# A change to a kernel

A Trainium2 kernel in Tile for eight cores. Each change is traced through the code before it is run; then its result is given, and at the end why.

## The inputs

From the reference program:

~~~python
kernel_name = 'mk_prb_d1_jaxref_r8_989fe9'
_drawn_inputs = setup_float32
def setup_float32(seed: int=0):
    np.random.seed(seed)
    _w = jnp.asarray
    def _L0_attn_setup():
        import jax, jax.numpy as jnp
        import numpy as np
        H = 16
        TOPK_RATIO = 0.05
        LN_EPS = 1e-05
        def _layernorm(t, gamma, beta):
            mu = t.mean(-1, keepdims=True)
            var = t.var(-1, keepdims=True)
            return (t - mu) * jax.lax.rsqrt(var + LN_EPS) * gamma + beta
        key = jax.random.key(0)
        ks = jax.random.split(key, 4)
        B, N, C = (2, 256, 128)
        x = jax.random.normal(ks[0], (B, N, C), dtype=jnp.float32)
        Wqkv = jax.random.normal(ks[1], (3 * C, C), dtype=jnp.float32) * (1.0 / np.sqrt(C))
        Wproj = jax.random.normal(ks[2], (C, C), dtype=jnp.float32) * (1.0 / np.sqrt(C))
        return {'x': x, 'Wqkv': Wqkv, 'bqkv': jnp.zeros((3 * C,), jnp.float32), 'q_gamma': jnp.ones((C // H,), jnp.float32), 'q_beta': jnp.zeros((C // H,), jnp.float32), 'k_gamma': jnp.ones((C // H,), jnp.float32), 'k_beta': jnp.zeros((C // H,), jnp.float32), 'alpha': jnp.full((H,), 0.5, jnp.float32), 'Wproj': Wproj, 'bproj': jnp.zeros((C,), jnp.float32)}
    _L0_attn_in = _L0_attn_setup()
    def _L0_ffn_setup():
        import jax, jax.numpy as jnp
        import numpy as np
        NUM_OPS, B, T, D = (8, 8, 64, 128)
        key = jax.random.key(0)
        k1, k2, k3, k4 = jax.random.split(key, 4)
        x = jax.random.normal(k1, (B, T, D), dtype=jnp.float32)
        W = jax.random.normal(k2, (NUM_OPS, D, D), dtype=jnp.float32) * 0.02
        b = jnp.zeros((NUM_OPS, D), dtype=jnp.float32)
        logits = 0.001 * jax.random.normal(k3, (NUM_OPS,), dtype=jnp.float32)
        u = jax.random.uniform(k4, (NUM_OPS,), dtype=jnp.float32, minval=1e-06, maxval=1.0 - 1e-06)
        return {'x': x, 'W': W, 'b': b, 'logits': logits, 'u': u}
    _L0_ffn_in = _L0_ffn_setup()
    _d = {'L0_attn_x': _L0_attn_in['x'], 'L0_attn_Wqkv': _L0_attn_in['Wqkv'], 'L0_attn_bqkv': _L0_attn_in['bqkv'], 'L0_attn_q_gamma': _L0_attn_in['q_gamma'], 'L0_attn_q_beta': _L0_attn_in['q_beta'], 'L0_attn_k_gamma': _L0_attn_in['k_gamma'], 'L0_attn_k_beta': _L0_attn_in['k_beta'], 'L0_attn_alpha': _L0_attn_in['alpha'], 'L0_attn_Wproj': _L0_attn_in['Wproj'], 'L0_attn_bproj': _L0_attn_in['bproj'], 'L0_ffn_W': _L0_ffn_in['W'], 'L0_ffn_b': _L0_ffn_in['b'], 'L0_ffn_logits': _L0_ffn_in['logits'], 'L0_ffn_u': _L0_ffn_in['u']}
    _x0 = _d['L0_attn_x']
    _d['L0_attn_x'] = jax.random.normal(jax.random.fold_in(jax.random.key(0), 1), (32, 256, 128), dtype=_x0.dtype)
    del _x0
    return _d
def setup_float32(seed=0):
    import zlib
    import numpy as np
    out = dict(_drawn_inputs(seed))
    spreads = {'L0_attn_bqkv': (0.0, 0.1),
     'L0_attn_q_gamma': (1.0, 0.2),
     'L0_attn_q_beta': (0.0, 0.1),
     'L0_attn_k_gamma': (1.0, 0.2),
     'L0_attn_k_beta': (0.0, 0.8),
     'L0_attn_alpha': (0.5, 0.6),
     'L0_attn_bproj': (0.0, 0.1),
     'L0_ffn_b': (0.0, 0.1)}
    factors = {}
    for name, (base, spread) in spreads.items():
        noise = np.random.default_rng([zlib.crc32(name.encode()), seed]).standard_normal(out[name].shape)
        drawn = base * np.exp(spread * noise) if base else spread * noise
        out[name] = jnp.asarray(drawn.astype(out[name].dtype))
    for name, factor in factors.items():
        out[name] = (out[name] * factor).astype(out[name].dtype)
    return out
def setup_inputs():
    return {k: jnp.asarray(v).astype(jnp.bfloat16) for k, v in setup_float32(0).items()}
~~~

## The kernel

This version passes the check below.

~~~python
import numpy as np
import ml_dtypes
import concourse.bass as bass
from concourse import mybir
F32, F16, BF16 = mybir.dt.float32, mybir.dt.float16, mybir.dt.bfloat16
ALU = mybir.AluOpType
AF = mybir.ActivationFunctionType
AX = mybir.AxisListType
NB = 4
SCALE = 1.0 / float(np.sqrt(8.0))
EPS = 1e-5
def input_shard_spec():
    return {"L0_attn_x": (("core_a", "core_b", "hbm"), None, None)}
def kernel(tc, ins, outs):
    nc = tc.nc
    V, A, G, T, S = nc.vector, nc.scalar, nc.gpsimd, nc.tensor, nc.sync
    x, out = ins["L0_attn_x"], outs[0]
    blk = (np.arange(128)[:, None] // 8 == np.arange(128)[None, :] // 8).astype(np.float32)
    eye = np.eye(128, dtype=np.float32)
    c16 = nc.inline_tensor(np.concatenate([eye, eye - blk / 8, blk], 1).astype(np.float16), name="c16")
    c32 = nc.inline_tensor((blk / 8).astype(np.float32), name="c32")
    pad = np.zeros((128, 2, 4, 32), np.float32)
    for j in range(4):
        pad[:, 0, j, 8 * j:8 * j + 8] = 1.0
        pad[:, 1, j, 8 * j:8 * j + 8] = 2e-8
    cbf = nc.inline_tensor(pad.reshape(128, 256).astype(ml_dtypes.bfloat16), name="cbf")
    io8 = nc.inline_tensor(np.tile(np.arange(8, dtype=np.float32), (128, 1)), name="io8")
    def dram_ap(t, off, ap):
        base = t[tuple(slice(None) for _ in t.shape)]
        return bass.AP(base.tensor, base.offset + off, ap)
    with (
        tc.sbuf_pool(name="const", bufs=1) as cp,
        tc.sbuf_pool(name="batch", bufs=2) as bp,
        tc.sbuf_pool(name="work", bufs=4) as wp,
        tc.psum_pool(name="ps", bufs=1) as pp,
    ):
        A.preload_act_table_set("natural_log_exp_and_others")
        xts = []
        for b in range(NB):
            xt = cp.tile([128, 2, 128], BF16, name=f"xt{b}")
            xts.append(xt)
        S.dma_start(out=xts[0][:], in_=x[0].rearrange("(p t) c -> p t c", t=2))
        k16 = cp.tile([128, 3, 128], F16, name="k16")
        A.dma_start(out=k16[:], in_=c16[:, :].rearrange("p (a b) -> p a b", a=3))
        ident, cmat, bmask = k16[:, 0, :], k16[:, 1, :], k16[:, 2, :]
        wq = cp.tile([128, 3, 128], BF16, name="wq")
        S.dma_start(out=wq[:], in_=ins["L0_attn_Wqkv"].rearrange("(s o) c -> o s c", s=3))
        bavg = cp.tile([128, 128], F32, name="bavg")
        A.dma_start(out=bavg[:], in_=c32[:, :])
        bqk = cp.tile([128, 2], BF16, name="bqk")
        S.dma_start(out=bqk[:], in_=dram_ap(ins["L0_attn_bqkv"], 0, [[1, 128], [128, 2]]))
        gbb = cp.tile([128, 4], BF16, name="gbb")
        for i, nm in enumerate(("L0_attn_q_gamma", "L0_attn_k_gamma", "L0_attn_q_beta", "L0_attn_k_beta")):
            (S if i % 2 else A).dma_start(out=gbb[:, i:i + 1], in_=dram_ap(ins[nm], 0, [[0, 16], [1, 8], [1, 1]]))
        for b in range(1, NB):
            S.dma_start(out=xts[b][:], in_=x[b].rearrange("(p t) c -> p t c", t=2))
        onesp = cp.tile([128, 2, 4, 32], BF16, name="onesp")
        S.dma_start(out=onesp[:], in_=cbf[:, :].rearrange("p (a j c) -> p a j c", a=2, j=4))
        bv = cp.tile([128, 128], BF16, name="bv")
        S.dma_start(out=bv[:], in_=dram_ap(ins["L0_attn_bqkv"], 256, [[0, 128], [1, 128]]))
        wp_ = cp.tile([128, 128], BF16, name="wp_")
        S.dma_start(out=wp_[:], in_=ins["L0_attn_Wproj"][:, :])
        wb = cp.tile([128, 8, 256], BF16, name="wb")
        S.dma_start(out=wb[:, :, 0:128], in_=ins["L0_ffn_W"].rearrange("n d e -> d n e"))
        A.dma_start(out=wb[:, :, 128:256], in_=dram_ap(ins["L0_ffn_b"], 0, [[0, 128], [128, 8], [1, 128]]))
        bpr = cp.tile([128, 128], BF16, name="bpr")
        S.dma_start(out=bpr[:], in_=dram_ap(ins["L0_attn_bproj"], 0, [[0, 128], [1, 128]]))
        alb = cp.tile([128, 1], BF16, name="alb")
        A.dma_start(out=alb[:], in_=dram_ap(ins["L0_attn_alpha"], 0, [[1, 16], [0, 8], [1, 1]]))
        lu = cp.tile([128, 2, 8], BF16, name="lu")
        S.dma_start(out=lu[:, 0, :], in_=dram_ap(ins["L0_ffn_logits"], 0, [[0, 128], [1, 8]]))
        A.dma_start(out=lu[:, 1, :], in_=dram_ap(ins["L0_ffn_u"], 0, [[0, 128], [1, 8]]))
        iota = cp.tile([128, 8], F32, name="iota")
        A.dma_start(out=iota[:], in_=io8[:, :])
        epst = cp.tile([128, 1], F32, name="epst")
        V.memset(epst[:], EPS)
        gb = cp.tile([128, 4], F32, name="gb")
        V.tensor_copy(gb[:], gbb[:])
        KP = [cp.tile([128, 4, 256], F16, name=f"KP{b}") for b in range(NB)]
        QP = [cp.tile([128, 4, 256], F16, name=f"QP{b}") for b in range(NB)]
        for b in range(NB):
            G.memset(KP[b][:], 1.0)
        QTM = [cp.tile([128, 2, 4, 4, 32], F16, name=f"QTM{b}") for b in range(2)]
        VP = [cp.tile([128, 2, 16, 32], BF16, name=f"VP{b}") for b in range(2)]
        VS = [cp.tile([128, 2, 132], BF16, name=f"VS{b}") for b in range(2)]
        for b in range(2):
            G.memset(QTM[b][:], 0.0)
            G.memset(VP[b][:], 0.0)
            G.memset(VS[b][:], 1.0)
        pw = pp.tile([128, 512], F32, name="ms", tag="ms", bufs=2)
        T.matmul(pw[:, 0:128], lhsT=wq[:, 0, :], rhs=cmat, start=True, stop=True)
        T.matmul(pw[:, 128:256], lhsT=wq[:, 1, :], rhs=cmat, start=True, stop=True)
        T.matmul(pw[:, 256:384], lhsT=wq[:, 2, :], rhs=ident, start=True, stop=True)
        T.matmul(pw[:, 384:386], lhsT=cmat, rhs=bqk[:], start=True, stop=True)
        wqk = cp.tile([128, 256], F16, name="wqk")
        A.copy(out=wqk[:], in_=pw[:, 0:256])
        wv = cp.tile([128, 128], BF16, name="wv")
        A.copy(out=wv[:], in_=pw[:, 256:384])
        bqc = cp.tile([128, 2], F32, name="bqc")
        A.copy(out=bqc[:], in_=pw[:, 384:386])
        late = {}
        def late_consts():
            pw2 = pp.tile([128, 512], F32, name="ms", tag="ms", bufs=2)
            T.matmul(pw2[:, 0:128], lhsT=wp_[:], rhs=ident, start=True, stop=True)
            wpt = cp.tile([128, 128], BF16, name="wpt")
            A.copy(out=wpt[:], in_=pw2[:, 0:128])
            al = cp.tile([128, 6], F32, name="al")
            A.activation(al[:, 0:1], alb[:], AF.Abs)
            A.activation(al[:, 1:2], al[:, 0:1], AF.Exp, scale=-1.0)
            A.activation(al[:, 2:3], alb[:], AF.Sign)
            V.tensor_scalar(al[:, 1:2], al[:, 1:2], 1.0, None, op0=ALU.add)
            V.reciprocal(al[:, 3:4], al[:, 1:2])
            V.tensor_scalar(al[:, 3:4], al[:, 3:4], -0.5, None, op0=ALU.add)
            V.tensor_tensor(al[:, 3:4], al[:, 3:4], al[:, 2:3], op=ALU.mult)
            V.tensor_scalar(al[:, 4:5], al[:, 3:4], 0.5, None, op0=ALU.add)
            V.tensor_scalar(al[:, 5:6], al[:, 3:4], -1.0, 0.5, op0=ALU.mult, op1=ALU.add)
            lm = cp.tile([128, 8], F32, name="lm")
            V.max(out=lm[:], in_=lu[:, 0, :])
            el = cp.tile([128, 8], F32, name="el")
            A.activation(el[:], lu[:, 0, :], AF.Exp, bias=lm[:, 0:1], scale=-1.0)
            lnu = cp.tile([128, 8], F32, name="lnu")
            A.activation(lnu[:], lu[:, 1, :], AF.Ln)
            sc = cp.tile([128, 8], F32, name="sc")
            V.tensor_tensor(sc[:], el[:], lnu[:], op=ALU.mult)
            sm = cp.tile([128, 8], F32, name="sm")
            V.max(out=sm[:], in_=sc[:])
            si = cp.tile([128, 8], mybir.dt.uint32, name="si")
            V.max_index(out=si[:], in_max=sm[:], in_values=sc[:])
            sif = cp.tile([128, 1], F32, name="sif")
            V.tensor_copy(sif[:], si[:, 0:1])
            oh = cp.tile([128, 8], F32, name="oh")
            V.tensor_scalar(oh[:], iota[:], sif[:], None, op0=ALU.is_equal)
            wsel = cp.tile([128, 256], F32, name="wsel")
            wtmp = cp.tile([128, 256], F32, name="wtmp")
            G.tensor_scalar(wsel[:], wb[:, 0, :], oh[:, 0:1], 1.0, op0=ALU.mult, op1=ALU.mult)
            for i in range(1, 8):
                G.tensor_scalar(wtmp[:], wb[:, i, :], oh[:, i:i + 1], 1.0, op0=ALU.mult, op1=ALU.mult)
                G.tensor_tensor(wsel[:], wsel[:], wtmp[:], op=ALU.add)
            wf = cp.tile([128, 128], BF16, name="wf")
            G.tensor_copy(wf[:], wsel[:, 0:128])
            bsum = cp.tile([128, 128], F32, name="bsum")
            G.tensor_tensor(bsum[:], wsel[:, 128:256], bpr[:], op=ALU.add)
            late.update(wpt=wpt, wf=wf, bsum=bsum, a=al[:, 4:5], na=al[:, 5:6])
        st = {}
        def prologue(b):
            xt = xts[b]
            bs = bp.tile([128, 2, 6], F32, name="bs")
            mv = bp.tile([128, 2, 2], F32, name="mv")
            for t in range(2):
                V.bn_stats(out=bs[:, t, :], in_=xt[:, t, :])
                V.bn_aggr(out=mv[:, t, :], in_=bs[:, t, :])
            rs = bp.tile([128, 2], F32, name="rs")
            A.activation(rs[:], mv[:, :, 1], AF.Ln, bias=epst[:])
            A.activation(rs[:], rs[:], AF.Exp, scale=-0.5)
            nm = bp.tile([128, 2], F32, name="nm")
            V.scalar_tensor_tensor(nm[:], mv[:, :, 0], -1.0, rs[:], op0=ALU.mult, op1=ALU.mult)
            xn = bp.tile([128, 2, 128], F16, name="xn")
            pt = pp.tile([128, 2, 128], F16, name="pt", tag="ms", bufs=2)
            xnT = bp.tile([128, 256], F16, name="xnT")
            for t in range(2):
                V.tensor_scalar(xn[:, t, :], xt[:, t, :], rs[:, t:t + 1], nm[:, t:t + 1], op0=ALU.mult, op1=ALU.add)
                T.transpose(pt[:, t, :], xn[:, t, :], ident)
            A.copy(out=xnT[:], in_=pt[:])
            pq = pp.tile([128, 2, 256], F32, name="pq", tag="ms", bufs=2)
            for i in range(2):
                T.matmul(pq[:, i, :], lhsT=wqk[:, 128 * i:128 * i + 128], rhs=xnT[:], start=True, stop=True)
            sq = bp.tile([128, 2, 256], F32, name="sq")
            for i in range(2):
                A.activation(sq[:, i, :], pq[:, i, :], AF.Square, bias=bqc[:, i:i + 1])
            pv = pp.tile([128, 2, 256], F32, name="pv", tag="ms", bufs=2)
            T.matmul(pv[:], lhsT=bavg[:], rhs=sq[:], start=True, stop=True)
            rq = bp.tile([128, 2, 256], F32, name="rq")
            A.activation(rq[:], pv[:], AF.Ln, bias=epst[:])
            A.activation(rq[:], rq[:], AF.Exp, scale=-0.5)
            qn = bp.tile([128, 2, 256], F32, name="qn")
            qk = bp.tile([128, 2, 256], F16, name="qk")
            for i in range(2):
                V.scalar_tensor_tensor(qn[:, i, :], pq[:, i, :], bqc[:, i:i + 1], rq[:, i, :], op0=ALU.add, op1=ALU.mult)
                G.tensor_scalar(qk[:, i, :], qn[:, i, :], gb[:, i:i + 1], gb[:, 2 + i:3 + i], op0=ALU.mult, op1=ALU.add)
                dst = (QP if i == 0 else KP)[b]
                for g in range(4):
                    for j in range(4):
                        (S if j % 2 else A).dma_start(out=dst[32 * g:32 * g + 8, j, :], in_=qk[32 * g + 8 * j:32 * g + 8 * j + 8, i, :])
            ptk = pp.tile([128, 2, 2, 128], F16, name="ptk", tag="ms", bufs=2)
            for t in range(2):
                for i in range(2):
                    T.transpose(ptk[:, t, i, :], qk[:, i, 128 * t:128 * t + 128], ident)
            qtm = QTM[b % 2]
            for t in range(2):
                A.copy(out=qtm[:, t, :, :, 0:8].rearrange("p j g d -> p g j d"),
                       in_=ptk[:, t, 0, :].rearrange("p (g j d) -> p g j d", g=4, j=4))
            mx = bp.tile([128, 64], F32, name="mx")
            tk = ptk[:].rearrange("p t i (h d) -> p (t i h) d", d=8)
            V.tensor_reduce(mx[:], tk, axis=AX.X, op=ALU.max)
            ls = bp.tile([128, 64, 8], F16, name="ls")
            V.tensor_tensor(ls[:], tk, mx[:].unsqueeze(2).to_broadcast([128, 64, 8]), op=ALU.subtract)
            ex = bp.tile([128, 2, 2, 128], F16, name="ex")
            A.activation(ex[:], ls[:].rearrange("p (t i h) d -> p t i (h d)", t=2, i=2), AF.Exp)
            sk = bp.tile([128, 2, 16], F32, name="sk")
            V.tensor_reduce(sk[:], ex[:, :, 1, :].rearrange("p t (h d) -> p t h d", d=8), axis=AX.X, op=ALU.add)
            V.reciprocal(sk[:], sk[:])
            kf = bp.tile([128, 2, 16, 8], F16, name="kf")
            for t in range(2):
                G.tensor_tensor(kf[:, t], ex[:, t, 1, :].rearrange("p (h d) -> p h d", d=8),
                                sk[:, t, :].unsqueeze(2).to_broadcast([128, 16, 8]), op=ALU.mult)
            pvv = pp.tile([128, 2, 128], F32, name="pvv", tag="ms", bufs=2)
            for t in range(2):
                T.matmul(pvv[:, t, :], lhsT=xnT[:, 128 * t:128 * t + 128], rhs=wv[:], start=True, stop=True)
            vs, vp = VS[b % 2], VP[b % 2]
            for t in range(2):
                V.tensor_tensor(vs[:, t, 0:128], pvv[:, t, :], bv[:], op=ALU.add)
                a = vp[:, t]
                dst = bass.AP(a.tensor, a.offset, [list(a.ap[0]), [128, 4], [40, 4], [1, 8]])
                G.tensor_copy(dst, vs[:, t, 0:128].rearrange("p (g j d) -> p g j d", g=4, j=4))
            pkv = pp.tile([128, 132], F32, name="pkv", tag="ms", bufs=2)
            for t in range(2):
                T.matmul(pkv[:, 0:129], lhsT=kf[:, t].rearrange("p h d -> p (h d)"), rhs=vs[:, t, 0:129], start=(t == 0), stop=(t == 1))
            kvb = bp.tile([128, 128], BF16, name="kvb")
            V.tensor_tensor(kvb[:], pkv[:, 0:128], bmask, op=ALU.mult)
            ks = bp.tile([128, 1], F32, name="ks")
            V.tensor_scalar(ks[:], pkv[:, 128:129], 1e-6, None, op0=ALU.add)
            ksb = bp.tile([128, 128], F16, name="ksb")
            V.tensor_scalar(ksb[:], bmask, ks[:], None, op0=ALU.mult)
            pe = pp.tile([128, 2, 128], F16, name="pe", tag="ms", bufs=2)
            for t in range(2):
                T.transpose(pe[:, t, :], ex[:, t, 0, :], ident)
            eqT = bp.tile([128, 256], F16, name="eqT")
            A.copy(out=eqT[:], in_=pe[:])
            pl = pp.tile([128, 2, 256], F32, name="pl", tag="ms", bufs=2)
            T.matmul(pl[:, 0, :], lhsT=kvb[:], rhs=eqT[:], start=True, stop=True)
            T.matmul(pl[:, 1, :], lhsT=ksb[:], rhs=eqT[:], start=True, stop=True)
            rl = bp.tile([128, 256], F32, name="rl")
            A.activation(rl[:], pl[:, 1, :], AF.Ln)
            A.activation(rl[:], rl[:], AF.Exp, scale=-1.0)
            ol = bp.tile([128, 256], F32, name="ol")
            V.scalar_tensor_tensor(ol[:], pl[:, 0, :], late["na"], rl[:], op0=ALU.mult, op1=ALU.mult)
            xr = bp.tile([128, 2, 128], F32, name="xr")
            for t in range(2):
                G.tensor_tensor(xr[:, t, :], xt[:, t, :], late["bsum"][:], op=ALU.add)
            st[b] = dict(xnT=xnT, ol=ol, xr=xr, vp=vp)
        def unit(b, j):
            qp, kp, qtm = QP[b], KP[b], QTM[b % 2]
            m8 = wp.tile([128, 2, 4, 16], F32, name="m8")
            for g in range(4):
                ps = pp.tile([128, 2, 256], F32, name="sc", tag="sc", bufs=3)
                s2 = wp.tile([128, 2, 256], F32, name="s2")
                for t in range(2):
                    T.matmul(ps[:, t, :], lhsT=qp[32 * g:32 * g + 8, j, 128 * t:128 * t + 128],
                             rhs=kp[32 * g:32 * g + 8, j, :], start=True, stop=True)
                for t in range(2):
                    V.max(out=m8[:, t, g, 0:8], in_=ps[:, t, :])
                for t in range(2):
                    V.match_replace(out=s2[:, t, :], in_to_replace=m8[:, t, g, 0:8], in_values=ps[:, t, :], imm_value=-3.0e38)
                for t in range(2):
                    V.max(out=m8[:, t, g, 8:16], in_=s2[:, t, :])
            v1, v12, v13 = m8[:, :, :, 0], m8[:, :, :, 11], m8[:, :, :, 12]
            q8 = qtm[:, :, j, :, 8]
            q9 = qtm[:, :, j, :, 9]
            q10 = qtm[:, :, j, :, 10]
            mg = wp.tile([128, 2, 4], F32, name="mg")
            A.activation(mg[:], v1, AF.Abs, scale=4e-6)
            G.tensor_scalar(q8, v1, -1.0, 1.0, op0=ALU.mult, op1=ALU.mult)
            u = wp.tile([128, 2, 4], F32, name="u")
            G.tensor_tensor(u[:], v12, v13, op=ALU.add)
            G.tensor_scalar(u[:], u[:], -0.5, 0.0, op0=ALU.mult, op1=ALU.add)
            G.tensor_tensor(u[:], u[:], mg[:], op=ALU.add)
            G.tensor_tensor(u[:], u[:], q8, op=ALU.subtract)
            G.tensor_copy(q9, u[:])
            G.tensor_tensor(q10, u[:], q9, op=ALU.subtract)
            pqa = pp.tile([128, 2, 128], F16, name="pqa", tag="ms", bufs=2)
            for t in range(2):
                T.transpose(pqa[:, t, :], qtm[:, t, j].rearrange("p g r -> p (g r)"), ident)
            qa = wp.tile([128, 256], F16, name="qa", bufs=2)
            A.copy(out=qa[:], in_=pqa[:])
            if j == 0:
                st[b]["av"] = pp.tile([128, 2, 256], F32, name="av", tag="av", bufs=1)
            av = st[b]["av"]
            es = []
            for g in range(4):
                pE = pp.tile([128, 2, 256], F32, name="st", tag="st", bufs=2)
                for mh in range(2):
                    T.matmul(pE[:, mh, :], lhsT=kp[32 * g:32 * g + 9, j, 128 * mh:128 * mh + 128],
                             rhs=qa[32 * g:32 * g + 9, :], start=True, stop=True)
                e = wp.tile([128, 2, 256], F16, name="e", bufs=8)
                A.activation(e[:], pE[:], AF.Exp, scale=SCALE)
                pT = pp.tile([128, 2, 256], F32, name="st", tag="st", bufs=2)
                for mh in range(2):
                    T.matmul(pT[:, mh, :], lhsT=kp[32 * g:32 * g + 11, j, 128 * mh:128 * mh + 128],
                             rhs=qa[32 * g:32 * g + 11, :], start=True, stop=True)
                sg = wp.tile([128, 2, 256], F16, name="sg", bufs=6)
                A.activation(sg[:], pT[:], AF.Sign)
                em = wp.tile([128, 2, 256], F16, name="em", bufs=8)
                G.tensor_tensor(em[:], e[:], sg[:], op=ALU.mult)
                es.append((e, em))
            for mh in range(2):
                for (which, src, slot) in (("v", 0, 0), ("v", 1, 0), ("o", 0, 1), ("o", 1, 1), ("z", 0, 1)):
                    for g in range(4):
                        h = 4 * g + j
                        lhsT = st[b]["vp"][:, mh, h, :] if which == "v" else onesp[:, 0 if which == "o" else 1, j, :]
                        first = j == 0 and mh == 0 and which == "v" and src == 0
                        last = j == 3 and mh == 1 and (which, src) in (("v", 1), ("z", 0))
                        T.matmul(av[32 * g:32 * g + 32, slot, :], lhsT=lhsT, rhs=es[g][src][:, mh, :],
                                 start=first, stop=last, skip_group_check=True)
        def epilogue(b):
            s = st[b]
            av = s["av"]
            rd = bp.tile([128, 256], F32, name="rd")
            A.activation(rd[:], av[:, 1, :], AF.Ln)
            A.activation(rd[:], rd[:], AF.Exp, scale=-1.0)
            o1 = bp.tile([128, 256], F32, name="o1")
            V.scalar_tensor_tensor(o1[:], av[:, 0, :], late["a"], rd[:], op0=ALU.mult, op1=ALU.mult)
            oT = bp.tile([128, 256], BF16, name="oT")
            G.tensor_tensor(oT[:], o1[:], s["ol"][:], op=ALU.add)
            pf = pp.tile([128, 2, 128], F32, name="pf", tag="ms", bufs=2)
            for t in range(2):
                T.matmul(pf[:, t, :], lhsT=s["xnT"][:, 128 * t:128 * t + 128], rhs=late["wf"][:], start=True, stop=False)
                T.matmul(pf[:, t, :], lhsT=oT[:, 128 * t:128 * t + 128], rhs=late["wpt"][:], start=False, stop=True)
            fin = bp.tile([128, 2, 128], BF16, name="fin")
            V.tensor_tensor(fin[:], pf[:], s["xr"][:], op=ALU.add)
            every = cp.tile([128, 8, 256], BF16, name=f"every{b}")
            with tc.collective(replica_groups=[list(range(8))], shared_outs=[every[:]], sems=1) as cc:
                (recv,) = cc.sems
                cc.remote_dma_broadcast_einops(every[:], fin[:].rearrange("p t c -> p (t c)"), remote_sem=recv, repeat="R p f -> S p R f")
                cc.wait_inc(recv, 16, acquire=[every[:]])
            S.dma_start(out=out.rearrange("(r b) (p t) c -> b p r (t c)", b=NB, t=2)[b], in_=every[:])
        late_consts()
        prologue(0)
        for b in range(NB):
            unit(b, 0)
            unit(b, 1)
            if b + 1 < NB:
                prologue(b + 1)
            unit(b, 2)
            unit(b, 3)
            epilogue(b)
~~~

## The check

Each version is built for the chip and then run in the instruction-level simulator with its race detector on. The run must end, and the outputs must be finite and agree with the reference within bounds. A version can fail by a data race, a semaphore race, a deadlock, NaN or inf, wrong values, a read of memory that it has not written, or a refusal by the build. The simulator fills memory that was never written with NaN and refuses most reads of bytes that still belong to an earlier tile. Tile gives a tile its slot at its first write; tiles of one tag take their slots in the order in which the code first writes them, while other ready work may be reordered; a deadlock over slots is found when the kernel is built. The race detector takes semaphore waits and drains, with what follows from them, as order. Queue order serves between TensorE's matmuls and transposes, except in the row-tile case below; on another engine it does not order a compute instruction's write after an earlier compute instruction's read, whatever the distance. It also counts as data races, when nothing orders them, two engines on one PSUM bank and 32-partition quadrant, reads included; two matmuls from different row tiles of one tiling mode into one bank and quadrant; and two Pool instructions in which different Q7 cores both read or both write the same 16 partitions, the cores being counted from each operand's start partition. A wait on an engine's compute instruction covers its earlier compute instructions. Most reads of SBUF or PSUM bytes last written under another tensor's name are refused, padding included.

## Change 1, to the kernel above

~~~diff
--- before.py
+++ after.py
@@ -104,22 +104,27 @@
             T.matmul(pw2[:, 0:128], lhsT=wp_[:], rhs=ident, start=True, stop=True)
             wpt = cp.tile([128, 128], BF16, name="wpt")
             A.copy(out=wpt[:], in_=pw2[:, 0:128])
+            yield
             al = cp.tile([128, 6], F32, name="al")
             A.activation(al[:, 0:1], alb[:], AF.Abs)
             A.activation(al[:, 1:2], al[:, 0:1], AF.Exp, scale=-1.0)
             A.activation(al[:, 2:3], alb[:], AF.Sign)
+            yield
             V.tensor_scalar(al[:, 1:2], al[:, 1:2], 1.0, None, op0=ALU.add)
             V.reciprocal(al[:, 3:4], al[:, 1:2])
             V.tensor_scalar(al[:, 3:4], al[:, 3:4], -0.5, None, op0=ALU.add)
             V.tensor_tensor(al[:, 3:4], al[:, 3:4], al[:, 2:3], op=ALU.mult)
             V.tensor_scalar(al[:, 4:5], al[:, 3:4], 0.5, None, op0=ALU.add)
             V.tensor_scalar(al[:, 5:6], al[:, 3:4], -1.0, 0.5, op0=ALU.mult, op1=ALU.add)
+            late.update(wpt=wpt, a=al[:, 4:5], na=al[:, 5:6])
+            yield
             lm = cp.tile([128, 8], F32, name="lm")
             V.max(out=lm[:], in_=lu[:, 0, :])
             el = cp.tile([128, 8], F32, name="el")
             A.activation(el[:], lu[:, 0, :], AF.Exp, bias=lm[:, 0:1], scale=-1.0)
             lnu = cp.tile([128, 8], F32, name="lnu")
             A.activation(lnu[:], lu[:, 1, :], AF.Ln)
+            yield
             sc = cp.tile([128, 8], F32, name="sc")
             V.tensor_tensor(sc[:], el[:], lnu[:], op=ALU.mult)
             sm = cp.tile([128, 8], F32, name="sm")
@@ -130,61 +135,77 @@
             V.tensor_copy(sif[:], si[:, 0:1])
             oh = cp.tile([128, 8], F32, name="oh")
             V.tensor_scalar(oh[:], iota[:], sif[:], None, op0=ALU.is_equal)
+            yield
             wsel = cp.tile([128, 256], F32, name="wsel")
             wtmp = cp.tile([128, 256], F32, name="wtmp")
             G.tensor_scalar(wsel[:], wb[:, 0, :], oh[:, 0:1], 1.0, op0=ALU.mult, op1=ALU.mult)
             for i in range(1, 8):
+                yield
                 G.tensor_scalar(wtmp[:], wb[:, i, :], oh[:, i:i + 1], 1.0, op0=ALU.mult, op1=ALU.mult)
                 G.tensor_tensor(wsel[:], wsel[:], wtmp[:], op=ALU.add)
             wf = cp.tile([128, 128], BF16, name="wf")
             G.tensor_copy(wf[:], wsel[:, 0:128])
             bsum = cp.tile([128, 128], F32, name="bsum")
             G.tensor_tensor(bsum[:], wsel[:, 128:256], bpr[:], op=ALU.add)
-            late.update(wpt=wpt, wf=wf, bsum=bsum, a=al[:, 4:5], na=al[:, 5:6])
+            late.update(wf=wf, bsum=bsum)
         st = {}
+        every = [cp.tile([128, 8, 256], BF16, name=f"every{b}") for b in range(NB)]
         def prologue(b):
+            s = st[b] = {}
             xt = xts[b]
             bs = bp.tile([128, 2, 6], F32, name="bs")
             mv = bp.tile([128, 2, 2], F32, name="mv")
             for t in range(2):
                 V.bn_stats(out=bs[:, t, :], in_=xt[:, t, :])
+            for t in range(2):
                 V.bn_aggr(out=mv[:, t, :], in_=bs[:, t, :])
+            yield
             rs = bp.tile([128, 2], F32, name="rs")
             A.activation(rs[:], mv[:, :, 1], AF.Ln, bias=epst[:])
             A.activation(rs[:], rs[:], AF.Exp, scale=-0.5)
+            yield
             nm = bp.tile([128, 2], F32, name="nm")
             V.scalar_tensor_tensor(nm[:], mv[:, :, 0], -1.0, rs[:], op0=ALU.mult, op1=ALU.mult)
             xn = bp.tile([128, 2, 128], F16, name="xn")
+            for t in range(2):
+                V.tensor_scalar(xn[:, t, :], xt[:, t, :], rs[:, t:t + 1], nm[:, t:t + 1], op0=ALU.mult, op1=ALU.add)
+            yield
             pt = pp.tile([128, 2, 128], F16, name="pt", tag="ms", bufs=2)
-            xnT = bp.tile([128, 256], F16, name="xnT")
-            for t in range(2):
-                V.tensor_scalar(xn[:, t, :], xt[:, t, :], rs[:, t:t + 1], nm[:, t:t + 1], op0=ALU.mult, op1=ALU.add)
+            xnT = s["xnT"] = bp.tile([128, 256], F16, name="xnT")
+            for t in range(2):
                 T.transpose(pt[:, t, :], xn[:, t, :], ident)
             A.copy(out=xnT[:], in_=pt[:])
+            yield
             pq = pp.tile([128, 2, 256], F32, name="pq", tag="ms", bufs=2)
             for i in range(2):
                 T.matmul(pq[:, i, :], lhsT=wqk[:, 128 * i:128 * i + 128], rhs=xnT[:], start=True, stop=True)
             sq = bp.tile([128, 2, 256], F32, name="sq")
             for i in range(2):
                 A.activation(sq[:, i, :], pq[:, i, :], AF.Square, bias=bqc[:, i:i + 1])
+            yield
             pv = pp.tile([128, 2, 256], F32, name="pv", tag="ms", bufs=2)
             T.matmul(pv[:], lhsT=bavg[:], rhs=sq[:], start=True, stop=True)
             rq = bp.tile([128, 2, 256], F32, name="rq")
             A.activation(rq[:], pv[:], AF.Ln, bias=epst[:])
             A.activation(rq[:], rq[:], AF.Exp, scale=-0.5)
+            yield
             qn = bp.tile([128, 2, 256], F32, name="qn")
             qk = bp.tile([128, 2, 256], F16, name="qk")
             for i in range(2):
                 V.scalar_tensor_tensor(qn[:, i, :], pq[:, i, :], bqc[:, i:i + 1], rq[:, i, :], op0=ALU.add, op1=ALU.mult)
                 G.tensor_scalar(qk[:, i, :], qn[:, i, :], gb[:, i:i + 1], gb[:, 2 + i:3 + i], op0=ALU.mult, op1=ALU.add)
-                dst = (QP if i == 0 else KP)[b]
+            yield
+            for j in range(4):
                 for g in range(4):
-                    for j in range(4):
-                        (S if j % 2 else A).dma_start(out=dst[32 * g:32 * g + 8, j, :], in_=qk[32 * g + 8 * j:32 * g + 8 * j + 8, i, :])
+                    for i in range(2):
+                        dst = (QP if i == 0 else KP)[b]
+                        eng = S if (b or (g + i) % 2 == 0) else A
+                        eng.dma_start(out=dst[32 * g:32 * g + 8, j, :], in_=qk[32 * g + 8 * j:32 * g + 8 * j + 8, i, :])
             ptk = pp.tile([128, 2, 2, 128], F16, name="ptk", tag="ms", bufs=2)
             for t in range(2):
                 for i in range(2):
                     T.transpose(ptk[:, t, i, :], qk[:, i, 128 * t:128 * t + 128], ident)
+            yield
             qtm = QTM[b % 2]
             for t in range(2):
                 A.copy(out=qtm[:, t, :, :, 0:8].rearrange("p j g d -> p g j d"),
@@ -192,29 +213,35 @@
             mx = bp.tile([128, 64], F32, name="mx")
             tk = ptk[:].rearrange("p t i (h d) -> p (t i h) d", d=8)
             V.tensor_reduce(mx[:], tk, axis=AX.X, op=ALU.max)
+            yield
             ls = bp.tile([128, 64, 8], F16, name="ls")
             V.tensor_tensor(ls[:], tk, mx[:].unsqueeze(2).to_broadcast([128, 64, 8]), op=ALU.subtract)
             ex = bp.tile([128, 2, 2, 128], F16, name="ex")
             A.activation(ex[:], ls[:].rearrange("p (t i h) d -> p t i (h d)", t=2, i=2), AF.Exp)
+            yield
             sk = bp.tile([128, 2, 16], F32, name="sk")
             V.tensor_reduce(sk[:], ex[:, :, 1, :].rearrange("p t (h d) -> p t h d", d=8), axis=AX.X, op=ALU.add)
             V.reciprocal(sk[:], sk[:])
+            pvv = pp.tile([128, 2, 128], F32, name="pvv", tag="ms", bufs=2)
+            for t in range(2):
+                T.matmul(pvv[:, t, :], lhsT=xnT[:, 128 * t:128 * t + 128], rhs=wv[:], start=True, stop=True)
+            yield
             kf = bp.tile([128, 2, 16, 8], F16, name="kf")
             for t in range(2):
                 G.tensor_tensor(kf[:, t], ex[:, t, 1, :].rearrange("p (h d) -> p h d", d=8),
                                 sk[:, t, :].unsqueeze(2).to_broadcast([128, 16, 8]), op=ALU.mult)
-            pvv = pp.tile([128, 2, 128], F32, name="pvv", tag="ms", bufs=2)
-            for t in range(2):
-                T.matmul(pvv[:, t, :], lhsT=xnT[:, 128 * t:128 * t + 128], rhs=wv[:], start=True, stop=True)
             vs, vp = VS[b % 2], VP[b % 2]
             for t in range(2):
                 V.tensor_tensor(vs[:, t, 0:128], pvv[:, t, :], bv[:], op=ALU.add)
+            yield
+            for t in range(2):
                 a = vp[:, t]
                 dst = bass.AP(a.tensor, a.offset, [list(a.ap[0]), [128, 4], [40, 4], [1, 8]])
                 G.tensor_copy(dst, vs[:, t, 0:128].rearrange("p (g j d) -> p g j d", g=4, j=4))
             pkv = pp.tile([128, 132], F32, name="pkv", tag="ms", bufs=2)
             for t in range(2):
                 T.matmul(pkv[:, 0:129], lhsT=kf[:, t].rearrange("p h d -> p (h d)"), rhs=vs[:, t, 0:129], start=(t == 0), stop=(t == 1))
+            yield
             kvb = bp.tile([128, 128], BF16, name="kvb")
             V.tensor_tensor(kvb[:], pkv[:, 0:128], bmask, op=ALU.mult)
             ks = bp.tile([128, 1], F32, name="ks")
@@ -226,110 +253,151 @@
                 T.transpose(pe[:, t, :], ex[:, t, 0, :], ident)
             eqT = bp.tile([128, 256], F16, name="eqT")
             A.copy(out=eqT[:], in_=pe[:])
+            yield
             pl = pp.tile([128, 2, 256], F32, name="pl", tag="ms", bufs=2)
             T.matmul(pl[:, 0, :], lhsT=kvb[:], rhs=eqT[:], start=True, stop=True)
             T.matmul(pl[:, 1, :], lhsT=ksb[:], rhs=eqT[:], start=True, stop=True)
             rl = bp.tile([128, 256], F32, name="rl")
             A.activation(rl[:], pl[:, 1, :], AF.Ln)
             A.activation(rl[:], rl[:], AF.Exp, scale=-1.0)
-            ol = bp.tile([128, 256], F32, name="ol")
+            yield
+            ol = s["ol"] = bp.tile([128, 256], F32, name="ol")
             V.scalar_tensor_tensor(ol[:], pl[:, 0, :], late["na"], rl[:], op0=ALU.mult, op1=ALU.mult)
-            xr = bp.tile([128, 2, 128], F32, name="xr")
-            for t in range(2):
-                G.tensor_tensor(xr[:, t, :], xt[:, t, :], late["bsum"][:], op=ALU.add)
-            st[b] = dict(xnT=xnT, ol=ol, xr=xr, vp=vp)
-        def unit(b, j):
-            qp, kp, qtm = QP[b], KP[b], QTM[b % 2]
-            m8 = wp.tile([128, 2, 4, 16], F32, name="m8")
-            for g in range(4):
-                ps = pp.tile([128, 2, 256], F32, name="sc", tag="sc", bufs=3)
-                s2 = wp.tile([128, 2, 256], F32, name="s2")
-                for t in range(2):
-                    T.matmul(ps[:, t, :], lhsT=qp[32 * g:32 * g + 8, j, 128 * t:128 * t + 128],
-                             rhs=kp[32 * g:32 * g + 8, j, :], start=True, stop=True)
-                for t in range(2):
-                    V.max(out=m8[:, t, g, 0:8], in_=ps[:, t, :])
-                for t in range(2):
-                    V.match_replace(out=s2[:, t, :], in_to_replace=m8[:, t, g, 0:8], in_values=ps[:, t, :], imm_value=-3.0e38)
-                for t in range(2):
-                    V.max(out=m8[:, t, g, 8:16], in_=s2[:, t, :])
+        U = {}
+        def scores(u, g):
+            b, j = divmod(u, 4)
+            qp, kp = QP[b], KP[b]
+            if g == 0:
+                U[u] = dict(m8=wp.tile([128, 2, 4, 16], F32, name="m8"), es=[])
+            ps = U[u]["ps", g] = pp.tile([128, 2, 256], F32, name="sc", tag="sc", bufs=2)
+            for t in range(2):
+                T.matmul(ps[:, t, :], lhsT=qp[32 * g:32 * g + 8, j, 128 * t:128 * t + 128],
+                         rhs=kp[32 * g:32 * g + 8, j, :], start=True, stop=True)
+        def topk(u, g):
+            ps, m8 = U[u].pop(("ps", g)), U[u]["m8"]
+            s2 = wp.tile([128, 2, 256], F32, name="s2")
+            for t in range(2):
+                V.max(out=m8[:, t, g, 0:8], in_=ps[:, t, :])
+            for t in range(2):
+                V.match_replace(out=s2[:, t, :], in_to_replace=m8[:, t, g, 0:8], in_values=ps[:, t, :], imm_value=-3.0e38)
+            for t in range(2):
+                V.max(out=m8[:, t, g, 8:16], in_=s2[:, t, :])
+        def stats(u):
+            b, j = divmod(u, 4)
+            m8, qtm = U[u]["m8"], QTM[b % 2]
             v1, v12, v13 = m8[:, :, :, 0], m8[:, :, :, 11], m8[:, :, :, 12]
-            q8 = qtm[:, :, j, :, 8]
-            q9 = qtm[:, :, j, :, 9]
-            q10 = qtm[:, :, j, :, 10]
+            q8, q9, q10 = (qtm[:, :, j, :, r] for r in (8, 9, 10))
             mg = wp.tile([128, 2, 4], F32, name="mg")
             A.activation(mg[:], v1, AF.Abs, scale=4e-6)
             G.tensor_scalar(q8, v1, -1.0, 1.0, op0=ALU.mult, op1=ALU.mult)
-            u = wp.tile([128, 2, 4], F32, name="u")
-            G.tensor_tensor(u[:], v12, v13, op=ALU.add)
-            G.tensor_scalar(u[:], u[:], -0.5, 0.0, op0=ALU.mult, op1=ALU.add)
-            G.tensor_tensor(u[:], u[:], mg[:], op=ALU.add)
-            G.tensor_tensor(u[:], u[:], q8, op=ALU.subtract)
-            G.tensor_copy(q9, u[:])
-            G.tensor_tensor(q10, u[:], q9, op=ALU.subtract)
-            pqa = pp.tile([128, 2, 128], F16, name="pqa", tag="ms", bufs=2)
+            w = wp.tile([128, 2, 4], F32, name="w")
+            G.tensor_tensor(w[:], v12, v13, op=ALU.add)
+            G.tensor_scalar(w[:], w[:], -0.5, 0.0, op0=ALU.mult, op1=ALU.add)
+            G.tensor_tensor(w[:], w[:], mg[:], op=ALU.add)
+            G.tensor_tensor(w[:], w[:], q8, op=ALU.subtract)
+            G.tensor_copy(q9, w[:])
+            G.tensor_tensor(q10, w[:], q9, op=ALU.subtract)
+        def stats_t(u):
+            b, j = divmod(u, 4)
+            qtm = QTM[b % 2]
+            pqa = pp.tile([128, 2, 128], F16, name="pqa", tag="pqa", bufs=1)
             for t in range(2):
                 T.transpose(pqa[:, t, :], qtm[:, t, j].rearrange("p g r -> p (g r)"), ident)
-            qa = wp.tile([128, 256], F16, name="qa", bufs=2)
+            qa = U[u]["qa"] = wp.tile([128, 256], F16, name="qa", bufs=2)
             A.copy(out=qa[:], in_=pqa[:])
-            if j == 0:
+        def weights(u, g, last):
+            b, j = divmod(u, 4)
+            kp, qa = KP[b], U[u]["qa"]
+            pE = pp.tile([128, 2, 256], F32, name="st", tag="st", bufs=2)
+            for mh in range(2):
+                T.matmul(pE[:, mh, :], lhsT=kp[32 * g:32 * g + 9, j, 128 * mh:128 * mh + 128],
+                         rhs=qa[32 * g:32 * g + 9, :], start=True, stop=True)
+            e = wp.tile([128, 2, 256], F16, name="e", bufs=12)
+            A.activation(e[:], pE[:], AF.Exp, scale=SCALE)
+            pT = pp.tile([128, 2, 256], F32, name="st", tag="st", bufs=2)
+            for mh in range(2):
+                T.matmul(pT[:, mh, :], lhsT=kp[32 * g:32 * g + 11, j, 128 * mh:128 * mh + 128],
+                         rhs=qa[32 * g:32 * g + 11, :], start=True, stop=True)
+            sg = wp.tile([128, 2, 256], F16, name="sg", bufs=6)
+            A.activation(sg[:], pT[:], AF.Sign)
+            em = wp.tile([128, 2, 256], F16, name="em", bufs=12)
+            (V if last else G).tensor_tensor(em[:], e[:], sg[:], op=ALU.mult)
+            U[u]["es"].append((e, em))
+        def av_mm(u, mh):
+            b, j = divmod(u, 4)
+            if j == 0 and mh == 0:
                 st[b]["av"] = pp.tile([128, 2, 256], F32, name="av", tag="av", bufs=1)
-            av = st[b]["av"]
-            es = []
-            for g in range(4):
-                pE = pp.tile([128, 2, 256], F32, name="st", tag="st", bufs=2)
-                for mh in range(2):
-                    T.matmul(pE[:, mh, :], lhsT=kp[32 * g:32 * g + 9, j, 128 * mh:128 * mh + 128],
-                             rhs=qa[32 * g:32 * g + 9, :], start=True, stop=True)
-                e = wp.tile([128, 2, 256], F16, name="e", bufs=8)
-                A.activation(e[:], pE[:], AF.Exp, scale=SCALE)
-                pT = pp.tile([128, 2, 256], F32, name="st", tag="st", bufs=2)
-                for mh in range(2):
-                    T.matmul(pT[:, mh, :], lhsT=kp[32 * g:32 * g + 11, j, 128 * mh:128 * mh + 128],
-                             rhs=qa[32 * g:32 * g + 11, :], start=True, stop=True)
-                sg = wp.tile([128, 2, 256], F16, name="sg", bufs=6)
-                A.activation(sg[:], pT[:], AF.Sign)
-                em = wp.tile([128, 2, 256], F16, name="em", bufs=8)
-                G.tensor_tensor(em[:], e[:], sg[:], op=ALU.mult)
-                es.append((e, em))
-            for mh in range(2):
-                for (which, src, slot) in (("v", 0, 0), ("v", 1, 0), ("o", 0, 1), ("o", 1, 1), ("z", 0, 1)):
-                    for g in range(4):
-                        h = 4 * g + j
-                        lhsT = st[b]["vp"][:, mh, h, :] if which == "v" else onesp[:, 0 if which == "o" else 1, j, :]
-                        first = j == 0 and mh == 0 and which == "v" and src == 0
-                        last = j == 3 and mh == 1 and (which, src) in (("v", 1), ("z", 0))
-                        T.matmul(av[32 * g:32 * g + 32, slot, :], lhsT=lhsT, rhs=es[g][src][:, mh, :],
-                                 start=first, stop=last, skip_group_check=True)
-        def epilogue(b):
+            av, es = st[b]["av"], U[u]["es"]
+            for (which, src, slot) in (("v", 0, 0), ("v", 1, 0), ("o", 0, 1), ("o", 1, 1), ("z", 0, 1)):
+                for g in range(4):
+                    h = 4 * g + j
+                    lhsT = VP[b % 2][:, mh, h, :] if which == "v" else onesp[:, 0 if which == "o" else 1, j, :]
+                    first = j == 0 and mh == 0 and which == "v" and src == 0
+                    last = j == 3 and mh == 1 and (which, src) in (("v", 1), ("z", 0))
+                    T.matmul(av[32 * g:32 * g + 32, slot, :], lhsT=lhsT, rhs=es[g][src][:, mh, :],
+                             start=first, stop=last, skip_group_check=True)
+        def epilogue(b, cc):
             s = st[b]
             av = s["av"]
             rd = bp.tile([128, 256], F32, name="rd")
             A.activation(rd[:], av[:, 1, :], AF.Ln)
             A.activation(rd[:], rd[:], AF.Exp, scale=-1.0)
+            yield
             o1 = bp.tile([128, 256], F32, name="o1")
             V.scalar_tensor_tensor(o1[:], av[:, 0, :], late["a"], rd[:], op0=ALU.mult, op1=ALU.mult)
             oT = bp.tile([128, 256], BF16, name="oT")
-            G.tensor_tensor(oT[:], o1[:], s["ol"][:], op=ALU.add)
+            (V if b == NB - 1 else G).tensor_tensor(oT[:], o1[:], s["ol"][:], op=ALU.add)
+            yield
+            xr = bp.tile([128, 2, 128], F32, name="xr")
+            for t in range(2):
+                G.tensor_tensor(xr[:, t, :], xts[b][:, t, :], late["bsum"][:], op=ALU.add)
             pf = pp.tile([128, 2, 128], F32, name="pf", tag="ms", bufs=2)
             for t in range(2):
                 T.matmul(pf[:, t, :], lhsT=s["xnT"][:, 128 * t:128 * t + 128], rhs=late["wf"][:], start=True, stop=False)
                 T.matmul(pf[:, t, :], lhsT=oT[:, 128 * t:128 * t + 128], rhs=late["wpt"][:], start=False, stop=True)
+            yield
             fin = bp.tile([128, 2, 128], BF16, name="fin")
-            V.tensor_tensor(fin[:], pf[:], s["xr"][:], op=ALU.add)
-            every = cp.tile([128, 8, 256], BF16, name=f"every{b}")
-            with tc.collective(replica_groups=[list(range(8))], shared_outs=[every[:]], sems=1) as cc:
-                (recv,) = cc.sems
-                cc.remote_dma_broadcast_einops(every[:], fin[:].rearrange("p t c -> p (t c)"), remote_sem=recv, repeat="R p f -> S p R f")
-                cc.wait_inc(recv, 16, acquire=[every[:]])
-            S.dma_start(out=out.rearrange("(r b) (p t) c -> b p r (t c)", b=NB, t=2)[b], in_=every[:])
-        late_consts()
-        prologue(0)
-        for b in range(NB):
-            unit(b, 0)
-            unit(b, 1)
-            if b + 1 < NB:
-                prologue(b + 1)
-            unit(b, 2)
-            unit(b, 3)
-            epilogue(b)
+            V.tensor_tensor(fin[:], pf[:], xr[:], op=ALU.add)
+            yield
+            cc.remote_dma_broadcast_einops(every[b][:], fin[:].rearrange("p t c -> p (t c)"), remote_sem=cc.sems[b], repeat="R p f -> S p R f")
+            cc.wait_inc(cc.sems[b], 16, acquire=[every[b][:]])
+            S.dma_start(out=out.rearrange("(r b) (p t) c -> b p r (t c)", b=NB, t=2)[b], in_=every[b][:])
+        NU = 4 * NB
+        LB, LV = 6, 12
+        with (
+            tc.manual_schedule(),
+            tc.collective(replica_groups=[list(range(8))], shared_outs=[e[:] for e in every], sems=NB) as cc,
+        ):
+            pro0 = prologue(0)
+            for _ in range(8):
+                next(pro0)
+            gens = [late_consts(), pro0]
+            scores(0, 0)
+            for i in range(4 * NU + LV + 2):
+                u, g = divmod(i, 4)
+                if i + 1 < 4 * NU:
+                    scores(*divmod(i + 1, 4))
+                if i < 4 * NU:
+                    topk(u, g)
+                if g == 0 and 1 <= u <= NU:
+                    stats(u - 1)
+                if g == 1 and 1 <= u <= NU:
+                    stats_t(u - 1)
+                if 0 <= i - LB < 4 * NU:
+                    weights(*divmod(i - LB, 4), last=i >= 4 * NU)
+                k = i - LV + 2
+                if k >= 0 and k % 4 in (0, 1) and k // 4 < NU:
+                    av_mm(k // 4, k % 4)
+                    if k % 16 == 13:
+                        gens.append(epilogue(k // 16, cc))
+                        continue
+                if i % 16 == 5 and i // 16 + 1 < NB:
+                    gens.append(prologue(i // 16 + 1))
+                for gen in list(gens):
+                    for _ in range(2 if i < 5 else 1):
+                        if next(gen, 1) is not None:
+                            gens.remove(gen)
+                            break
+            for gen in gens:
+                for _ in gen:
+                    pass
~~~

### Trace

**Step 1. Hunks in order.**
- `late_consts` becomes a generator. `late.update` is split: `wpt`, `a` and `na` early, `wf` and `bsum` at the end. It takes one `ms` tile, `pw2`.
- `every` tiles are created up front, four of 128x8x256 bf16 in `cp`.
- `prologue` becomes a generator. It opens with `s = st[b] = {}`. `pvv` moves before `kf`, the QP/KP DMAs change order and queues, and `xr` leaves.
- `unit` is split into `scores`, `topk`, `stats`, `stats_t`, `weights` and `av_mm`. Tag `sc` goes from 3 to 2 bufs, a new tag `pqa` has 1, and `e`/`em` go from 8 to 12. The last unit's `em` may run on V.
- `epilogue` becomes a generator with `xr` inside, and uses `cc.sems[b]`.
- A driver runs under `tc.manual_schedule()` and one collective with `sems=NB`.

**Step 2. PSUM total.** Tags are `ms` 2, `sc` 2, `pqa` 1, `st` 2 and `av` 1, which is 8 banks. Each tile is at most 2x256 fp32 = 2 KiB, one bank. The eight banks of the Trainium skill's PSUM page are exactly filled. This closes.

**Step 3. Segments of the generators.** Prologue, by yield: 1 `bs`/`mv`; 2 `rs`; 3 `nm`, `xn`; 4 `pt`, `xnT`; 5 `pq`, `sq`; 6 `pv`, `rq`; 7 `qn`, `qk`; 8 DMAs, `ptk`; 9 `qtm`, `mx`; 10 `ls`, `ex`; 11 `sk`, `pvv`; 12 `kf`, `vs`; 13 `vp`, `pkv`; 14 `kvb` to `eqT`; 15 `pl`, `rl`; 16 `ol`, end. Epilogue: 1 `rd`; 2 `o1`, `oT`; 3 `xr`, `pf`; 4 `fin`; 5 broadcast, wait, store.

**Step 4. First trips: are the `late` entries there in time?** Eight `next(pro0)` calls run segments 1 to 8. With two steps per trip while `i < 5`, trip 0 runs late 1-2 and pro0 9-10, trip 1 runs late 3-4 and pro0 11-12, and trip 3 runs pro0 15-16. `late["na"]` is set in late segment 3 (trip 1) and read in pro0 segment 16 (trip 3). The late generator has 13 segments, ten by trip 4 and the last at trip 7. `wf` and `bsum` are first read at an epilogue's segment 3, far later. A finished generator makes `next(gen, 1)` return 1 and is removed. No missing name.

**Step 5. Unit pipeline, u=0.** `scores(0,0)` precedes the loop, and trip i issues scores i+1 before `topk` i, so two `sc` slots hold i and i+1. `topk(0,3)` is at i=3, `stats(0)` at 4, `stats_t(0)` at 5 and `weights(0,0..3)` at 6 to 9. `k = i - 10`, so `av_mm(0,0)` is at 10 and `av_mm(0,1)` at 11. Last unit: `stats(15)` at 64, weights 66 to 69, `av_mm` 70 and 71, and the loop ends at 77. Every producer precedes its consumer.

**Step 6. `e`/`em` slots.** Unit u's four tiles live from 4u+6 to 4u+11. By then two tiles of unit u+1 have been written (4u+10 and 4u+11). Six live tiles fit in 12.

**Step 7. `av`, one slot.** `av_mm(3,1)` is at k=13, i=23. `epilogue(0)` is appended there and `continue` skips the generators for that trip. Epilogue segment 1 (A reads `av`) is at 24 and segment 2 (V reads `av`) at 25. `av_mm(4,0)`, k=16, is at i=26. Both reads precede the next first write, so `av` does not jam.

**Step 8. Where prologue and epilogue meet.** `prologue(1)` is appended at i=5 and runs segment n at i=4+n, ending at 20. `prologue(2)` is appended at i=21: segment 1 at 21, 2 at 22, none at 23, 3 at 24, 4 at 25, 5 at 26, 6 at 27. `epilogue(0)` runs 1 at 24, 2 at 25, 3 at 26, 4 at 27. The list order is [prologue(2), epilogue(0)], so within a trip the prologue's code comes first.

**Step 9. Can `ms` jam at trip 27?** At 26 `pq(2)` and then `pf(0)` take the two slots. At 27 `pv(2)` is written before `fin(0)` reads `pf`. `pv` waits for `fin` on V, whose own needs are `pf`, `xr` and a free `fin` slot. V's earlier work in that trip is `topk`, whose scores are already issued. On separate queues this resolves, so it is not a cycle by itself.

**Step 10. `xnT`, two slots in `bp`.** `xnT = s["xnT"] = bp.tile([128, 256], F16, name="xnT")` uses the pool's `bufs=2`. `xnT(0)` and `xnT(1)` hold both. The last reader of `xnT(0)` is `T.matmul(pf[:, t, :], lhsT=s["xnT"][:, 128 * t:128 * t + 128], ...)` in epilogue(0) segment 3, trip 26. The last reader of `xnT(1)` is in epilogue(1), after i=39. Does the third tile arrive before the first is released? Its first write is `A.copy(out=xnT[:], in_=pt[:])` in prologue(2) segment 4, trip 25. So that copy must wait for the `pf(0)` matmuls of trip 26.

**Step 11. Is that wait satisfiable?** On TensorE at trip 26 the prologue runs first: `T.matmul(pq[:, i, :], ..., rhs=xnT[:], ...)` reads `xnT(2)`, so it waits for the A copy. The `pf(0)` matmuls come after it in the same trip. The chain is: `pq(2)` needs the copy into `xnT(2)`; the copy needs `xnT(0)` released; that release needs the `pf(0)` matmuls; and these stand behind `pq(2)` on TensorE, where the matmuls start and complete in program order.

Could the scheduler lift `pf(0)` ahead of `pq(2)`? Both carry `tag="ms"`, and tiles of one tag are first written in the code's order, so `pf` may not be written before `pq`. The cycle remains even with other work reordered.

**Step 12. Was the order safe before?** There `epilogue(0)` was emitted at the end of trip b=0, and `prologue(2)` only after `unit(1, 1)`, so `xnT(0)` was already finished. The interleaving removes that. The `continue` delays the prologue by one trip only, which puts segment 5 and epilogue segment 3 in the same trip, in the wrong order.

**Step 13. Remaining places.** `QTM[0]` is rewritten by prologue(2) segment 9 at trip 30, after `stats_t(3)` at 17. `VP[0]` is rewritten at 34, after `av_mm(3,1)` at 23. `ol(2)` comes at 37, after epilogue(0) read `ol(0)` at 25. Four semaphores serve four broadcasts, one each. V's `em` multiply reads SBUF f16, which is legal. None of these is met before the cycle.

**Step 14. Weighing.** The `xnT` cycle is fixed by the trip numbers and holds on every schedule that keeps the tag order. A slot deadlock is found at build, ahead of any simulated value. The `ms` squeeze of step 9 is secondary. The forecast is a deadlock over the slots of `xnT`, with `pq(2)` and `pf(0)` in the loop.

Verdict before the run: it deadlocks (chance of passing: 4 in 100).

### Result

The version deadlocked.

~~~text
concourse.bass_interp.DeadlockException: Deadlock detected!
Tile xnT_1256 (needed by I-1259, InstTensorCopy from kernel.py::177) is waiting for a slot of tag 'xnT' (without tag= or offset=, a tile's tag is its name) of pool 'batch' (bufs=2); all of that tag's slots are held by xnT_209, xnT_533.
If the tiles on a line above must be live at the same time, raise bufs= for their tag or give some of them another tag.
Core 0, ins I-1278, InstActivation from kernel.py::316 deadlocked waiting for instruction I-1259, InstTensorCopy from kernel.py::177 to start in instruction I-1278
Core 0, ins I-1283, InstActivation from kernel.py::322 deadlocked waiting for instruction I-1278, InstActivation from kernel.py::316 to start in instruction I-1283
Core 0, ins I-1285, InstTensorTensor from kernel.py::324 deadlocked waiting for instruction I-1283, InstActivation from kernel.py::322 to complete in instruction I-1285
Core 0, ins I-1285, InstTensorTensor from kernel.py::324 deadlocked waiting for instruction I-1278, InstActivation from kernel.py::316 to complete in instruction I-1285
Core 0, ins I-1308, InstMatmult from kernel.py::181 deadlocked waiting for instruction I-1259, InstTensorCopy from kernel.py::177 to complete in instruction I-1308
Core 0, ins I-1309, InstMatmult from kernel.py::181 deadlocked waiting for instruction I-1259, InstTensorCopy from kernel.py::177 to complete in instruction I-1309
Core 0, ins I-1309, InstMatmult from kernel.py::181 deadlocked waiting for instruction I-1308, InstMatmult from kernel.py::181 to start in instruction I-1309
Core 0, ins I-1311, InstActivation from kernel.py::184 deadlocked waiting for instruction I-1308, InstMatmult from kernel.py::181 to complete in instruction I-1311
Core 0, ins I-1311, InstActivation from kernel.py::184 deadlocked waiting for instruction I-1309, InstMatmult from kernel.py::181 to complete in instruction I-1311
Core 0, ins I-1311, InstActivation from kernel.py::184 deadlocked wait
~~~

## Trying a fix

Steps 10 and 11 found it: xnT_1256 is `xnT(2)`, first written by the copy I-1259; xnT_209 and xnT_533 fill both slots; I-1308 and I-1309 are `pq(2)`, ahead of `pf(0)`. The message is cut. A third slot keeps the interleaving; reordering trips would leave the wait.

~~~diff
--- before.py
+++ after.py
@@ -172,5 +172,5 @@
             yield
             pt = pp.tile([128, 2, 128], F16, name="pt", tag="ms", bufs=2)
-            xnT = s["xnT"] = bp.tile([128, 256], F16, name="xnT")
+            xnT = s["xnT"] = bp.tile([128, 256], F16, name="xnT", bufs=3)
             for t in range(2):
                 T.transpose(pt[:, t, :], xn[:, t, :], ident)
~~~

With three slots, `xnT(2)` needs no release at trip 25, and `xnT(3)` at 41 takes the slot freed at 26. The cost is 512 bytes per partition. `ol` stays within two slots. At trips 27 and 43 `pv` waits for `fin`, but V needs nothing behind `pv` on TensorE. The remaining risk is a race or collective fault that the build deadlock hid, which the trace cannot exclude. Chance of passing: 82 in 100.

The patched version passed the check.

The pass confirms that a third `xnT` slot ends the deadlock and that it hid no second fault the check can see; the patched version was not run on a chip. It cures the fault, adds no order, keeps the interleaving and gives up 512 bytes per partition. "reordering trips would leave the wait" is no reason against another order: the wait does no harm where the `pf(0)` matmuls stand ahead of `pq(2)` on TensorE. By the code, running the epilogue before the prologue within a trip would put them there; that order was not run. Starting the prologue two trips later would not serve, since its `QP` and `KP` DMAs would then be issued in trip 31, after `scores(8, 0)` reads those tiles.

## Why change 1 failed

A tile cannot get its first write until its tag has a free slot, and a slot is freed only after the last access to the tile that holds it, here a read. Here the copy into `xnT(2)` waits for the `pf(0)` matmuls to release `xnT(0)`, and in TensorE's queue they stand behind `pq(2)`, which reads what that copy writes. Before the change `xnT` had the same two slots, protected because `epilogue(0)` was emitted before `prologue(2)`.

On a chip. The build stops while the instructions are being ordered, so no program exists and nothing reaches a chip.

The trace in hindsight. Steps 10 and 11 decided it and hold. The message shows the slot holders, the waiting copy and `pq` waiting for it; the trip numbers and the place of `pf` come from the code, since the printed part of the message does not name `pf`.

Step 12 is false in "The `continue` delays the prologue by one trip only, which puts segment 5 and epilogue segment 3 in the same trip": without it both would fall at i=25, since it shifts the two generators alike. The pairing comes from the prologue being appended at i=21 and the epilogue at i=23.

Step 9 rightly found no cycle in the `ms` squeeze: the patched version keeps those lines and passes.

To carry over. When a straight-line kernel is re-emitted as interleaved generators, list for each tile of a rotating tag the trip of its first write and the trip of the last access to the tile it replaces. If the write comes first, check whether anything that this access needs, the work ahead of it in its own queue included, waits in turn for the write. If nothing does, the write only waits.
